# A change to a kernel

A Trainium2 kernel in raw Bass. Each change is traced through the code before it is run; then its result is given, and at the end why.

## The inputs

The reference program's inputs, by name, type and shape:

~~~text
L0_attn_x: float32 [1, 2048, 256]
L0_attn_wq_down: float32 [128, 256]
L0_attn_q_norm_w: float32 [128]
L0_attn_wq_up: float32 [2048, 128]
L0_attn_wq_rope: float32 [1024, 128]
L0_attn_wkv_down: float32 [64, 256]
L0_attn_kv_norm_w: float32 [64]
L0_attn_wkv_up: float32 [4096, 64]
L0_attn_wk_rope: float32 [64, 256]
L0_attn_wo: float32 [256, 2048]
L0_ffn_wq_gate: int32 [704, 256]
L0_ffn_s_gate: float32 [704]
L0_ffn_wq_up: int32 [704, 256]
L0_ffn_s_up: float32 [704]
L0_ffn_wq_down: int32 [256, 704]
L0_ffn_s_down: float32 [256]
L0_c: float32 [1, 256]
L0_wmod: float32 [256, 1536]
~~~

## The kernel

This version passes the check below. Parts that the changes do not touch are left out, as marked.

~~~python
from contextlib import ExitStack
import numpy as np
import concourse.bass as bass
from concourse import mybir
F32 = mybir.dt.float32
F32R = mybir.dt.float32r
BF16 = mybir.dt.bfloat16
I32 = mybir.dt.int32
ALU = mybir.AluOpType
ACT = mybir.ActivationFunctionType
AX = mybir.AxisListType
P = 128
S = 2048
D = 256
DH = D // P
H = 16
PAIRS = H // 2
NOPE, ROPE, VD = 128, 64, 128
QR, KR = 128, 64
HID = 704
HB = 6
TT = S // P
C = 512
NC = S // C
CB = C // P
HLAST = HID - (HB - 1) * P
ZERO_POINT = 128.0
NEG = -1.0e30
SCALE = float(1.0 / np.sqrt(NOPE + ROPE))
LN_EPS, RMS_EPS = 1e-5, 1e-6
UNITS = [CB * (c + 1) for c in range(NC)]
U0 = [sum(UNITS[:c]) for c in range(NC + 1)]
STEPS = U0[NC]
PIECES = 2 * STEPS
LEAD = 22
def in_place(nc, stack, name, shape, dt, dt_after):
    with nc.sbuf_tensor(f"{name}_first", shape, dt) as first:
        pass
    return first, stack.enter_context(nc.sbuf_tensor(name, shape, dt_after))
def build(nc, x, wq_down, q_norm_w, wq_up, wq_rope, wkv_down, kv_norm_w, wkv_up, wk_rope, wo,
          wq_gate, s_gate, wq_up_ffn, s_up, wq_down_ffn, s_down, cvec, wmod,
          ident_c, masks_c, rope_nat, rope_q, out):
    with ExitStack() as base:
        base.enter_context(nc.allow_non_contiguous_dma(reason="vectors of a few hundred elements laid over the partitions"))
        def sb(stack, name, shape, dt=F32):
            return stack.enter_context(nc.sbuf_tensor(name, shape, dt))
        def sem(name):
            return base.enter_context(nc.semaphore(name))
        ps = base.enter_context(nc.psum_tensor("ps", [P, 8, C], F32))
        wq_d = nc.dram_tensor("wq_scratch", (PAIRS, P, 2 * 2 * P), F32, kind="Internal").ap()
        o_d = nc.dram_tensor("o_scratch", (PAIRS, P, S), F32, kind="Internal").ap()
        l_d = nc.dram_tensor("l_scratch", (H, S), F32, kind="Internal").ap()
        ffn_d = nc.dram_tensor("ffn_scratch", (P, 3, DH * HB * P), F32, kind="Internal").ap()
        r_d = nc.dram_tensor("r_scratch", (H, S), F32, kind="Internal").ap()
        X = sb(base, "X", [P, TT, D])
# ... lines 56 to 60 left out
        WVO, WVL = in_place(nc, base, "WVO", [P, PAIRS, D], F32, F32R)
# ... lines 62 to 67 left out
        LP = sb(base, "LP", [P, 2, 2 * S // P])
        results_stored = [sem(f"results_stored_{c}") for c in range(NC)]
        def pair_rows(d, p):
            rows = d[2 * p:2 * p + 2, :] if isinstance(p, int) else d[bass.ds(2 * p, 2), :]
            return rows.rearrange("h (a n) -> (h a) n", n=2 * S // P)
# ... lines 73 to 75 left out
        with ExitStack() as early:
            FI, FW = [], []
# ... lines 78 to 82 left out
            FTD = sb(early, "ffn_down_t", [P, HB * D])
        attn_kept = base.enter_context(ExitStack())
        QT = [sb(attn_kept, n, [P, S], F32R) for n in ("qt_hi", "qt_lo")]
        K = [[sb(attn_kept, f"k{v}_{n}", [P, S], F32R) for n in ("hi", "lo")] for v in range(2)]
        KN = sb(attn_kept, "KN", [P, TT, 192])
        with ExitStack() as scratch:
            Z = sb(scratch, "Z", [P, TT, D])
            hT = sb(scratch, "hT", [P, DH, S])
            WU = sb(scratch, "WU", [P, H, QR])
            WKV = sb(scratch, "WKV", [P, 2 * H, KR])
            WR = sb(scratch, "WR", [P, PAIRS, QR])
            WO = sb(scratch, "WO", [P, DH, H * VD])
            WMOD = sb(scratch, "WMOD", [P, DH, 6 * D])
            WD = WVO
            WDT = sb(scratch, "WDT", [P, DH, D])
# ... lines 98 to 101 left out
            WQ = sb(scratch, "WQ", [P, PAIRS, 2, 2, P], F32R)
            fsc = sb(scratch, "fsc", [P, 2, HB])
            fsd = sb(scratch, "fsd", [P, 2, DH])
            PJ = Z
            SQ = WU[:, :, :].rearrange("p h r -> p (h r)")[:, 0:TT // 2 * 192].rearrange("p (t c) -> p t c", c=192)
# ... lines 107 to 109 left out
            FT = [FTD[:, :], FTh[:, 0:DH * HB * P], FTh[:, DH * HB * P:2 * DH * HB * P]]
# ... lines 111 to 119 left out
            def j_proj(k):
                return first_job["PROJ"] + k if k < TT // 4 else first_job["PROJ2"] + k - TT // 4
# ... lines 122 to 135 left out
            HT = TT // 2
            def emptied_count(job):
                return sum(1 for e in jobs[:job + 1] if e == jobs[job])
            def wait_emptied(e, job):
                e.wait_ge(emptied[jobs[job]], emptied_count(job))
            def by_half(k, hf):
                return rs[:, k, :].rearrange("p (s t) -> p s t", s=2)[:, :, HT * hf:HT * hf + HT]
            with nc.Block() as block:
# ... lines 144 to 170 left out
                def _(e):
# ... lines 172 to 191 left out
                    for hf in range(2):
# ... lines 193 to 197 left out
                        for o, (f0, f1, op) in enumerate(((cosn, sinn, ALU.subtract), (sinn, cosn, ALU.add))):
                            e.tensor_tensor(rope_tmp[:, 0, :, :], kr[:, :, :, 0], f0, ALU.mult).then_inc(pool_step, 1)
                            e.tensor_tensor(rope_tmp[:, 1, :, :], kr[:, :, :, 1], f1, ALU.mult).then_inc(pool_step, 1)
                            done += 2
                            e.wait_ge(pool_step, done)
                            for m in (0, 2):
                                last = e.tensor_tensor(kn[:, :, m, :, o], rope_tmp[:, 0, :, :], rope_tmp[:, 1, :, :], op)
# ... lines 205 to 209 left out
                def _(e):
# ... lines 211 to 247 left out
                    for k in range(3 * NC):
# ... lines 249 to 253 left out
                        else:
                            e.activation(hi, ps[:, (J_QK + k) % 8, :], ACT.Identity, scale=kvw[:, kind - 1:kind]).then_inc(qk_high, 1)
                    e.wait_ge(ffn_stored, 32)
                    for k in range(0, H // 2, 2):
# ... lines 258 to 264 left out
                def _(e):
                    steps = [0]
                    def settle(ins):
                        steps[0] += 1
                        ins.then_inc(dve_step, 1)
                        e.wait_ge(dve_step, steps[0])
                    v = nc.vector
                    def measure(hf):
                        for t in range(HT * hf, HT * hf + HT):
                            if t % 4 == 0:
                                e.wait_ge(x_landed[t // 4], 16)
                            last = v.bn_stats(st[:, t, :], X[:, t, :])
                        settle(last)
                        for t in range(HT * hf, HT * hf + HT):
                            last = v.bn_aggr(mv[:, t, :], st[:, t, :])
                        settle(last)
                        ts = slice(HT * hf, HT * hf + HT)
                        settle(v.tensor_scalar(rs[:, 2, ts], mv[:, ts, 1], LN_EPS, None, ALU.add))
                        v.reciprocal(rs[:, 0, ts], rs[:, 2, ts]).then_inc(var_rec, 1)
                    def refine(tmp, root, a):
                        settle(v.tensor_tensor(tmp, root, root, ALU.mult))
                        settle(v.tensor_tensor(tmp, tmp, a, ALU.mult))
                        settle(v.tensor_scalar(tmp, tmp, -0.5, 1.5, ALU.mult, ALU.add))
                        return v.tensor_tensor(root, root, tmp, ALU.mult)
                    def norm(hf):
                        e.wait_ge(std_ready, hf + 1)
                        ts = slice(HT * hf, HT * hf + HT)
                        settle(refine(rs[:, 0, ts], rs[:, 1, ts], rs[:, 2, ts]))
                        for t in range(HT * hf, HT * hf + HT):
                            v.tensor_scalar(Z[:, t, :], X[:, t, :], mv[:, t, 0:1], rs[:, 1, t:t + 1],
                                            ALU.subtract, ALU.mult).then_inc(z_ready, 1)
# ... lines 296 to 310 left out
                    v.tensor_scalar(scale1[:, 2:4], modc[:, 8:10], 1.0, None, ALU.add)
                    for n, k in enumerate((2, 5)):
                        g = modc[:, 2 * k:2 * k + 2]
                        v.tensor_scalar(small[:, 2 * n:2 * n + 2], g, 0.0, 2.0, ALU.is_ge, ALU.mult)
                        last = v.tensor_scalar(small[:, 4 + 2 * n:6 + 2 * n], g, -1.0, None, ALU.mult)
                    settle(last)
                    for n, k in enumerate((2, 5)):
                        g = modc[:, 2 * k:2 * k + 2]
                        v.tensor_scalar(small[:, 8 + 2 * n:10 + 2 * n], small[:, 2 * n:2 * n + 2], -1.0, None, ALU.add)
                        last = v.tensor_tensor(small[:, 12 + 2 * n:14 + 2 * n], g, small[:, 4 + 2 * n:6 + 2 * n], ALU.max)
                    settle(last)
                    settle(v.tensor_scalar(small[:, 16:20], small[:, 12:16], 0.25, None, ALU.max))
                    settle(v.tensor_tensor(gates[:, :], small[:, 16:20], small[:, 8:12], ALU.mult))
                    e.wait_ge(ident_landed, 16)
# ... lines 325 to 368 left out
                    for k in range(3 * NC):
                        e.wait_ge(qk_high, k + 1)
                        tg, kind = k // 3, k % 3
                        hi, lo = (t[:, C * tg:C * tg + C] for t in (QT if kind == 0 else K[kind - 1]))
                        full = ps[:, (J_QK + k) % 8, :]
                        if kind == 0:
                            v.tensor_tensor(lo, full, hi.bitcast(F32), ALU.subtract).then_inc(emptied["V"], 1)
                        else:
                            v.scalar_tensor_tensor(lo, full, kvw[:, kind - 1:kind], hi.bitcast(F32), ALU.mult, ALU.subtract).then_inc(emptied["V"], 1)
                    e.wait_ge(ffn_stored, 32)
                    for k in range(1, H // 2, 2):
# ... lines 380 to 386 left out
                def _(e):
                    t_ = nc.tensor
                    def bank(job):
                        if job >= 8:
                            wait_emptied(e, job - 8)
                        return ps[:, job % 8, :]
                    def project_tokens(ks):
                        for k in ks:
                            b = bank(j_proj(k))
                            if k % 2 == 0:
                                wait_emptied(e, J_ZT + 2 * (k // 2) + 1)
                            for n in range(2):
                                t = 2 * k + n
                                for a in range(DH):
                                    last = t_.matmul(b[:, D * n:D * n + D], hT[:, a, P * t:P * t + P], WDT[:, a, :], start=(a == 0), stop=(a == DH - 1))
                            last.then_inc(filled, 1)
# ... lines 403 to 409 left out
                    def modulation(b, columns):
                        for n in columns:
                            for a in range(DH):
                                last = t_.matmul(b[:, n:n + 1], WMOD[:, a, n * P:(n + 1) * P], cc[:, 4, a:a + 1], start=(a == 0), stop=(a == DH - 1))
                        last.then_inc(filled, 1)
# ... lines 415 to 456 left out
                    for k in range(3 * NC):
                        tg, kind = k // 3, k % 3
                        b = bank(J_QK + k)
                        for n in range(CB):
                            t = CB * tg + n
                            if kind == 0:
                                e.wait_ge(q_nat_ready[t // HT], t % HT + 1)
                            else:
                                e.wait_ge(kv_nat_ready, t + 1)
                                e.wait_ge(rope_nat_ready, 2 * (t // HT) + 2)
                            src = (PJ[:, t, 0:QR], KN[:, t, 64:192], KN[:, t, 0:128])[kind]
                            last = t_.transpose(b[:, P * n:P * n + P], src, ident[:, :])
                        last.then_inc(filled, 1)
# ... lines 470 to 485 left out
        with ExitStack() as work:
            WS = sb(work, "WS", [P, 2, 2, P], F32R)
            ropeT = sb(work, "ropeT", [P, 2, S])
            Qf = sb(work, "Qf", [P, 2, C])
            QH = sb(work, "QH", [P, NC, 2, C], F32R)
            QL = sb(work, "QL", [P, NC, 2, C], F32R)
            RF = sb(work, "RF", [P, C])
            RS = sb(work, "RS", [P, C])
            RC = sb(work, "RC", [P, C])
# ... lines 495 to 497 left out
            MB = sb(work, "MB", [P, 3, 2, C])
            PT = sb(work, "PT", [P, 4, 2, C])
            acc = sb(work, "acc", [P, 2, 2, C])
            weights_staged, tables_landed = sem("weights_staged"), [sem(f"tables_landed_{c}") for c in range(NC)]
            q_abs, q_rope = sem("q_abs_projected"), sem("q_rope_projected")
            q_abs_copied, rope_copied, rope_swapped, rope_mul, q_full = (
                sem("q_abs_copied"), sem("rope_copied"), sem("rope_swapped"), sem("rope_mul"), sem("q_full"))
            q_high, q_low = sem("q_high"), sem("q_low")
            piece_ready, piece_reduced, row_max, max_split = sem("piece_ready"), sem("piece_reduced"), sem("row_max"), sem("max_split")
            max_spread, shift_ready = sem("max_spread"), sem("shift_ready")
            scores_ready, shifted, probs_ready, probs_summed, probs_used = (
                sem("scores_ready"), sem("shifted"), sem("probs_ready"), sem("probs_summed"), sem("probs_used"))
            out_copied, sums_ready, sums_copied = sem("out_copied"), sem("sums_ready"), sem("sums_copied")
            pair_sums_landed, pair_inverted, inverses_stored = sem("pair_sums_landed"), sem("pair_inverted"), sem("inverses_stored")
            N0, O_BANK, MISC = 4, 6, 7
            MB_SLOT = [1, 2, 1, 0]
            FIRST_PROJECTED, FIRST_ROTATED = [0, 0, 4, 10], [0, 2, 6, 12]
            SPARE = [0, 1, 2, 3, O_BANK]
            def spare_bank(c, m):
                return SPARE[(2 * c + m) % len(SPARE)]
            MISC_AT = {
                3: [("max", 2, 0, 0)], 4: [("max", 2, 1, 0)], 5: [("sum", 0)],
                6: [("abs", 0)], 7: [("rope", 0)], 8: [("cos", 0)], 10: [("sin", 0)], 11: [("turn", 0)],
                12: [("abs", 1)], 13: [("sum", 1)], 14: [("rope", 1)], 15: [("cos", 1)], 17: [("sin", 1)], 18: [("turn", 1)],
                19: [("max", 3, 0, 0)], 20: [("max", 3, 1, 0)], 21: [("abs", 2)], 22: [("rope", 2)],
                23: [("max", 0, 0, 1)], 24: [("max", 0, 1, 1), ("cos", 2)], 26: [("sum", 2), ("sin", 2)], 27: [("turn", 2)],
                31: [("max", 1, 0, 1)], 32: [("max", 1, 1, 1)],
                34: [("abs", 3)], 35: [("rope", 3)], 36: [("cos", 3)], 37: [("sin", 3)], 38: [("turn", 3)], 39: [("sum", 3)],
            }
            TURN = ("cos", "sin", "turn")
            def step_of(u):
                d, u = divmod(u, STEPS)
                c = max(k for k in range(NC) if U0[k] <= u)
                return d, c, u - U0[c]
            def piece(w, k):
                d, c, j = step_of(w)
                i = 2 * j + k
                hd, r = divmod(i, CB * (c + 1))
                b, pc = divmod(r, c + 1)
                return d, c, i, hd, b, pc, C * pc, min(C, P * (CB * c + b + 1) - C * pc)
            def first_col(c, j):
                return P * max(0, j - CB * c)
            def wait(e, s, value):
                if not isinstance(value, int) or value > 0:
                    e.wait_ge(s, value)
            def job(p, c):
                return NC * p + c
            order = [ev for u in sorted(MISC_AT) for ev in MISC_AT[u] if ev[0] not in TURN]
            order_last = [ev for ev in order if ev[0] == "sum" or (ev[0] == "max" and not ev[3])]
            def wait_misc(e, p, ev, last_pair):
                evs = order_last if last_pair else order
                k = evs.index(ev)
                prev, q = (evs[k - 1], p) if k else (order[-1], p - 1)
                if k == 0 and isinstance(p, int) and p == 0:
                    e.wait_ge(shift_ready, 4)
                    return
                if prev[0] == "max":
                    wait(e, shift_ready, 2 * job(q + prev[3], prev[1]) + prev[2] + 1)
                elif prev[0] == "sum":
                    wait(e, sums_copied, job(q, prev[1]) + 1)
                elif prev[0] == "abs":
                    wait(e, q_abs_copied, 2 * job(q + 1, prev[1]) + 2)
                else:
                    wait(e, rope_copied, job(q + 1, prev[1]) + 1)
            def run_pairs(e, prologue, body):
                prologue()
                body(0, False)
                with e.Fori(1, PAIRS - 1) as p:
                    body(p, False)
                body(PAIRS - 1, True)
            with nc.Block() as block:
                @block.sync
                def _(e):
                    def stage(p):
                        src = wq_d[p, :, :] if isinstance(p, int) else wq_d[bass.ds(p, 1), :, :].rearrange("g p n -> p (g n)")
                        e.dma_start(WS[:, :, :, :].rearrange("p a m r -> p (a m r)").bitcast(F32), src).then_inc(weights_staged, 16)
                    def store(p, c):
                        e.wait_ge(out_copied, job(p, c) + 1)
                        cols = slice(C * c, C * c + C)
                        if isinstance(p, int):
                            o_dst, l_dst = o_d[p, :, cols], l_d[2 * p:2 * p + 2, cols]
                        else:
                            o_dst = o_d[bass.ds(p, 1), :, cols].rearrange("g p n -> p (g n)")
                            l_dst = l_d[bass.ds(2 * p, 2), cols]
                        e.dma_start(o_dst, Osb[:, c % 2, :]).then_inc(results_stored[c], 16)
                        e.wait_ge(sums_copied, job(p, c) + 1)
                        e.dma_start(l_dst, Lsb[0:64:32, c % 2, :]).then_inc(results_stored[c], 16)
                    def body(p, last):
                        if not last:
                            e.wait_ge(q_rope, job(p, NC - 1) + 1)
                            stage(p + 1)
                        first = isinstance(p, int) and p == 0
                        if not first:
                            load_sums(p)
                        for c in range(NC):
                            if c >= 2 and not last:
                                exchange(job(p + 1, c))
                            store(p, c)
                            if c == 0 and not first:
                                store_inverses(p)
                            if c < 2 and not last:
                                exchange(job(p + 1, c))
                    def exchange(g):
                        e.wait_ge(rope_copied, g + 1)
                        for o in range(2):
                            e.dma_start(RS[o:P:2, :], RF[1 - o:P:2, :]).then_inc(rope_swapped, 16)
                    def load_sums(p):
                        for c in range(NC):
                            e.wait_ge(results_stored[c], 32 * p)
                        e.dma_start(LP[:, 0, :], pair_rows(l_d, p - 1)).then_inc(pair_sums_landed, 16)
                    def store_inverses(p):
                        e.wait_ge(pair_inverted, p)
                        e.dma_start(pair_rows(r_d, p - 1), LP[:, 1, :]).then_inc(inverses_stored, 16)
                    def prologue():
                        stage(0)
                        for c in range(NC):
                            cols = slice(C * c, C * c + C)
                            e.dma_start(ropeT[:, :, cols], rope_q[:, :, cols].rearrange("k p n -> p k n")).then_inc(tables_landed[c], 16)
                        for c in range(NC):
                            exchange(c)
# ... lines 618 to 620 left out
                def _(e):
                    t_ = nc.tensor
                    def project(c, m, done, bank=MISC):
                        for k, (w, q) in enumerate(((0, 0), (0, 1), (1, 0))):
                            last = t_.matmul(ps[:, bank, :], WS[:, w, m, :], QT[q][:, C * c:C * c + C], start=(k == 0), stop=(k == 2))
                        last.then_inc(done, 1)
                    def spread_maxima(c, hd, g):
                        e.wait_ge(max_split, 2 * (g + 1))
                        for b in range(CB):
                            for part in range(2):
                                col = mhl[:, part, hd * CB + b:hd * CB + b + 1]
                                last = t_.matmul(ps[:, MISC, P * b:P * b + P], col.to_broadcast([P, P]), identb[:, :],
                                                 start=(part == 0), stop=(part == 1))
                        last.then_inc(max_spread, 1)
                    def sum_columns(p, c):
                        e.wait_ge(probs_summed, STEPS * p + U0[c + 1])
                        for hd in range(2):
                            last = t_.matmul(ps[32 * hd:32 * hd + 32, MISC, :], ones[:, 0:32], acc[:, c % 2, hd, :], start=True, stop=True)
                        last.then_inc(sums_ready, 1)
                    def misc(p, ev, last_pair):
                        kind, c = ev[0], ev[1]
                        if kind in TURN or last_pair and ev not in order_last:
                            return
                        wait_misc(e, p, ev, last_pair)
                        if kind == "max":
                            spread_maxima(c, ev[2], job(p + ev[3], c))
                        elif kind == "sum":
                            sum_columns(p, c)
                        else:
                            if kind == "abs":
                                e.wait_ge(weights_staged, 16 * (p + 2))
                            project(c, ("abs", "rope").index(kind), {"abs": q_abs, "rope": q_rope}[kind])
                    def max_pieces(p, w, last_pair):
                        for k in range(2):
                            d, c, i, hd, b, pc, key, width = piece(w, k)
                            if d and last_pair:
                                return
                            if i == 0:
                                e.wait_ge(q_high, job(p + d, c) + 1)
                            wait(e, piece_reduced, PIECES * p + 2 * w + k - 1)
                            diag = pc == c
                            last = t_.matmul(ps[:, N0 + k, 0:max(width, 2 * P)], QH[:, c, hd, P * b:P * b + P],
                                             K[hd][0][:, key:key + max(width, 2 * P)], start=True, stop=not diag)
                            if diag:
                                last = t_.matmul(ps[:, N0 + k, width - P:width], identb[:, :], maskb[:, 0, :], start=False, stop=True)
                            last.then_inc(piece_ready, 1)
                    def scores(p, u, last_pair):
                        d, c, j = step_of(u)
                        if d and last_pair:
                            return
                        if j == 0:
                            e.wait_ge(q_low, job(p + d, c) + 1)
# ... lines 673 to 676 left out
                        for hd in range(2):
                            b = 2 * (u % 2) + hd
                            for k, (w, q) in enumerate(((0, QH), (0, QL), (1, QH))):
                                last = t_.matmul(ps[:, b, xm:C], K[hd][w][:, P * j:P * j + P], q[:, c, hd, xm:C], start=(k == 0),
                                                 stop=(k == 2 and not masked))
                            if masked:
                                last = t_.matmul(ps[:, b, x0:x0 + P], identb[:, :], maskb[:, 1, :], start=False, stop=True)
                        last.then_inc(scores_ready, 1)
                    def weigh_values(p, u):
                        _, c, j = step_of(u)
                        e.wait_ge(probs_ready, STEPS * p + u + 1)
                        if j == 0:
                            wait(e, out_copied, job(p, c))
                        x0 = first_col(c, j)
                        for hd in range(2):
                            last = t_.matmul(ps[64 * hd:64 * hd + 64, O_BANK, x0:C], KN[:, j, 64:128], PT[:, u % 4, hd, x0:C],
                                             start=(j == 0), stop=(j == UNITS[c] - 1))
                        last.then_inc(probs_used, 1)
                    def body(p, last_pair):
                        for u in range(STEPS):
                            scores(p, u + 2, last_pair)
                            late = [ev for ev in MISC_AT.get(u, []) if ev == ("sum", 3)]
                            for ev in MISC_AT.get(u, []):
                                if ev not in late:
                                    misc(p, ev, last_pair)
                            max_pieces(p, u + LEAD, last_pair)
                            weigh_values(p, u)
                            for ev in late:
                                misc(p, ev, last_pair)
                    def project_first(c):
                        for m, done in enumerate((q_abs, q_rope)):
                            n = 2 * c + m - len(SPARE)
                            if n >= 0:
                                if n % 2 == 0:
                                    e.wait_ge(q_abs_copied, 2 * (n // 2) + 2)
                                else:
                                    e.wait_ge(rope_copied, n // 2 + 1)
                            project(c, m, done, spare_bank(c, m))
                    def prologue():
                        e.wait_ge(weights_staged, 16)
                        for w in range(LEAD):
                            for c in range(NC):
                                if w == FIRST_PROJECTED[c]:
                                    project_first(c)
                            max_pieces(0, w, False)
                            for c in range(2):
                                if w == U0[c + 1] + 1:
                                    for hd in range(2):
                                        wait(e, shift_ready, 2 * c + hd)
                                        spread_maxima(c, hd, c)
                        e.wait_ge(q_abs_copied, 2 * NC)
                        e.wait_ge(rope_copied, NC)
                        scores(0, 0, False)
                        scores(0, 1, False)
                    run_pairs(e, prologue, body)
                @block.vector
                def _(e):
                    v = nc.vector
                    def turn(part, c, g):
                        if part == "cos":
                            e.wait_ge(rope_copied, g + 1)
                            wait(e, q_full, 2 * g)
                            v.tensor_tensor(RC[:, :], RF[:, :], ropeT[:, 0, C * c:C * c + C], ALU.mult).then_inc(rope_mul, 1)
                        elif part == "sin":
                            e.wait_ge(rope_swapped, 32 * (g + 1))
                            v.tensor_tensor(RS[:, :], RS[:, :], ropeT[:, 1, C * c:C * c + C], ALU.mult).then_inc(rope_mul, 1)
                        else:
                            e.wait_ge(rope_mul, 2 * (g + 1))
                            wait(e, q_low, g)
                            v.tensor_tensor(Qf[64:128, 0, :], RC[64:128, :], RS[64:128, :], ALU.add).then_inc(q_full, 1)
                            v.tensor_tensor(Qf[0:64, 1, :], RC[0:64, :], RS[0:64, :], ALU.add).then_inc(q_full, 1)
                    def reduce_pieces(p, w, last_pair):
                        for k in range(2):
                            d, c, i, hd, b, pc, key, width = piece(w, k)
                            if d and last_pair:
                                return
                            e.wait_ge(piece_ready, PIECES * p + 2 * w + k + 1)
                            v.reduce_max(mp[:, c % 2, hd * CB + b, pc:pc + 1], ps[:, N0 + k, 0:width], AX.X).then_inc(piece_reduced, 1)
                        if i == 2 * UNITS[c] - 1:
                            split_maxima(PIECES * p + 2 * w + 2, c, job(p + d, c))
                    def split_maxima(pieces_done, c, g):
                        e.wait_ge(piece_reduced, pieces_done)
                        v.reduce_max(mrow[:, :], mp[:, c % 2, :, 0:c + 1], AX.X).then_inc(row_max, 1)
                        e.wait_ge(row_max, g + 1)
                        wait(e, max_spread, 2 * g)
                        v.tensor_copy(mhl[:, 0, :], mrow[:, :]).then_inc(max_split, 1)
                        e.wait_ge(max_split, 2 * g + 1)
                        v.tensor_tensor(mhl[:, 1, :], mrow[:, :], mhl[:, 0, :], ALU.subtract).then_inc(max_split, 1)
                    def shift(p, u, last_pair):
                        d, c, j = step_of(u)
                        if d and last_pair:
                            return
                        if j == 0:
                            e.wait_ge(shift_ready, 2 * job(p + d, c) + 2)
                        e.wait_ge(scores_ready, STEPS * p + u + 1)
                        wait(e, probs_used, STEPS * p + u - 3)
                        wait(e, probs_summed, STEPS * p + u - 3)
                        x0 = first_col(c, j)
                        b = 2 * (u % 2)
                        v.tensor_tensor(PT[:, u % 4, :, x0:C], ps[:, b:b + 2, x0:C], MB[:, MB_SLOT[c], :, x0:C], ALU.subtract).then_inc(shifted, 1)
                    def invert_sums(p):
                        e.wait_ge(pair_sums_landed, 16 * p)
                        wait(e, inverses_stored, 16 * (p - 1))
                        v.reciprocal(LP[:, 1, :], LP[:, 0, :]).then_inc(pair_inverted, 1)
                    def body(p, last_pair):
                        for u in range(STEPS):
                            if u == 3 and not (isinstance(p, int) and p == 0):
                                invert_sums(p)
                            shift(p, u + 2, last_pair)
                            reduce_pieces(p, u + LEAD, last_pair)
                            for ev in MISC_AT.get(u, []):
                                if ev[0] in TURN and not last_pair:
                                    turn(ev[0], ev[1], job(p + 1, ev[1]))
                    def prologue():
                        for w in range(LEAD):
                            if w in FIRST_ROTATED:
                                c = FIRST_ROTATED.index(w)
                                e.wait_ge(tables_landed[c], 16)
                                for part in TURN:
                                    turn(part, c, c)
                            reduce_pieces(0, w, False)
                        shift(0, 0, False)
                        shift(0, 1, False)
                    run_pairs(e, prologue, body)
                @block.scalar
                def _(e):
                    def copy_abs(g, bank=MISC):
                        e.wait_ge(q_abs, g + 1)
                        wait(e, q_low, g)
                        e.activation(Qf[0:64, 0, :], ps[0:64, bank, :], ACT.Copy).then_inc(q_abs_copied, 1)
                        e.activation(Qf[64:128, 1, :], ps[64:128, bank, :], ACT.Copy).then_inc(q_abs_copied, 1)
                    def copy_rope(g, bank=MISC):
                        e.wait_ge(q_rope, g + 1)
                        wait(e, q_full, 2 * g)
                        e.activation(RF[:, :], ps[:, bank, :], ACT.Copy).then_inc(rope_copied, 1)
                    def high_part(c, g):
                        e.wait_ge(q_abs_copied, 2 * (g + 1))
                        e.wait_ge(q_full, 2 * (g + 1))
                        e.activation(QH[:, c, :, :], Qf[:, :, :], ACT.Copy).then_inc(q_high, 1)
                    def copy_shift(c, hd, g):
                        e.wait_ge(max_spread, 2 * g + hd + 1)
                        e.activation(MB[:, MB_SLOT[c], hd, :], ps[:, MISC, :], ACT.Copy).then_inc(shift_ready, 1)
                    def wait_stored(p, c):
                        wait(e, results_stored[(c + 2) % NC], 32 * (p + c // 2))
                    def copy_sums(p, c):
                        g = job(p, c)
                        e.wait_ge(sums_ready, g + 1)
                        wait_stored(p, c)
                        e.activation(Lsb[:, c % 2, :], ps[0:64, MISC, :], ACT.Copy).then_inc(sums_copied, 1)
                    def copy_output(p, c):
                        g = job(p, c)
                        e.wait_ge(probs_used, STEPS * p + U0[c + 1])
                        wait_stored(p, c)
                        e.activation(Osb[:, c % 2, :], ps[:, O_BANK, :], ACT.Copy).then_inc(out_copied, 1)
                    def exponentials(p, u, last_pair):
                        d, c, j = step_of(u)
                        if d and last_pair:
                            return
                        e.wait_ge(shifted, STEPS * p + u + 1)
                        x0 = first_col(c, j)
                        e.activation(PT[:, u % 4, :, x0:C], PT[:, u % 4, :, x0:C], ACT.Exp, scale=SCALE).then_inc(probs_ready, 1)
                    def body(p, last_pair):
                        for u in range(STEPS):
                            for ev in MISC_AT.get(u, []):
                                if ev[0] == "abs" and not last_pair:
                                    copy_abs(job(p + 1, ev[1]))
                                if ev[0] == "rope" and not last_pair:
                                    copy_rope(job(p + 1, ev[1]))
                                if ev[0] == "max" and not (last_pair and ev[3]):
                                    copy_shift(ev[1], ev[2], job(p + ev[3], ev[1]))
                                if ev[0] == "sum" and ev[1] < NC - 1:
                                    copy_sums(p, ev[1])
                            exponentials(p, u + 2, last_pair)
                            for ev in MISC_AT.get(u, []):
                                if ev[0] == "turn" and not last_pair:
                                    high_part(ev[1], job(p + 1, ev[1]))
                            if u + 1 in U0:
                                c = U0.index(u + 1) - 1
                                copy_output(p, c)
                                if c == NC - 1:
                                    copy_sums(p, c)
                    def prologue():
                        for c in range(NC):
                            copy_rope(c, spare_bank(c, 1))
                            copy_abs(c, spare_bank(c, 0))
                            if c == 2:
                                copy_shift(0, 0, 0)
                                copy_shift(0, 1, 0)
                            high_part(c, c)
                        copy_shift(1, 0, 1)
                        copy_shift(1, 1, 1)
                        exponentials(0, 0, False)
                        exponentials(0, 1, False)
                    run_pairs(e, prologue, body)
                @block.gpsimd
                def _(e):
                    def low_part(c, g):
                        e.wait_ge(q_high, g + 1)
                        e.tensor_tensor(QL[:, c, :, :], Qf[:, :, :], QH[:, c, :, :].bitcast(F32), ALU.subtract).then_inc(q_low, 1)
                    def sum_probs(p, u, last_pair):
                        d, c, j = step_of(u)
                        if d and last_pair:
                            return
                        e.wait_ge(probs_ready, STEPS * p + u + 1)
                        wait(e, probs_summed, STEPS * p + u)
                        x0 = first_col(c, j)
                        a, pt = acc[:, c % 2, :, x0:C], PT[:, u % 4, :, x0:C]
                        if j == 0:
                            wait(e, sums_ready, job(p + d, c) - 1)
                            e.tensor_tensor(a, pt, ones[:, 0:1].unsqueeze(2).to_broadcast([P, 2, C]), ALU.mult).then_inc(probs_summed, 1)
                        else:
                            e.tensor_tensor(a, a, pt, ALU.add).then_inc(probs_summed, 1)
                    def body(p, last_pair):
                        for u in range(STEPS):
                            sum_probs(p, u + 2, last_pair)
                            for ev in MISC_AT.get(u, []):
                                if ev[0] == "turn" and not last_pair:
                                    low_part(ev[1], job(p + 1, ev[1]))
                    def prologue():
                        for c in range(NC):
                            low_part(c, c)
                        sum_probs(0, 0, False)
                        sum_probs(0, 1, False)
                    run_pairs(e, prologue, body)
        attn_kept.close()
        project_and_feed(nc, sb, sem, ps, X, ident, modc, scale1, st, mv, rs, WVO, WVL, LP, results_stored, pair_rows,
                         o_d, l_d, r_d, ffn_d, out)
def project_and_feed(nc, sb, sem, ps, X, ident, modc, scale1, st, mv, rs, WVO, WVL, LP, results_stored, pair_rows,
                     o_d, l_d, r_d, ffn_d, out):
    G = 2
    with ExitStack() as work:
        def full_then_low(name, shape):
            return in_place(nc, work, name, shape, F32, F32R)
        WVH = sb(work, "wvo_hi", [P, PAIRS, D], F32R)
        WTH = sb(work, "wt_hi", [P, 2, DH, HB * P], F32R)
        WTF, WTL = full_then_low("wt_lo", [P, 2, DH, HB * P])
        WDH = sb(work, "wdn_hi", [P, HB, D], F32R)
        WDF, WDL = full_then_low("wdn_lo", [P, HB, D])
        Z = sb(work, "Z2", [P, 2, CB, D])
        hH = sb(work, "hH", [P, DH, C], F32R)
        hF, hL = full_then_low("h_lo", [P, DH, C])
        SG = sb(work, "SG", [P, 2, C])
        AH = sb(work, "act_hi", [P, HB, C], F32R)
        AF, AL = full_then_low("act_lo", [P, HB, C])
        OF, OL = full_then_low("out_lo", [P, 2, PAIRS, C])
        OH = sb(work, "out_hi", [P, 2, PAIRS, C], F32R)
        RB = sb(work, "RB", [P, PAIRS, C])
# ... lines 924 to 937 left out
        NG = PAIRS // G
# ... lines 939 to 941 left out
                def load_outputs(c, g):
                    if c >= 2:
                        e.wait_ge(projected, 2 * (c - 1))
                    e.dma_start(OF[:, c % 2, G * g:G * g + G, :],
                                o_d[G * g:G * g + G, :, C * c:C * c + C].rearrange("g p n -> p g n")).then_inc(outputs_landed[c % 2][g], 16)
                def load_inverses(c, g):
                    if c:
                        e.wait_ge(normalised, NG * (c - 1) + g + 1)
                    for o in range(2):
                        src = r_d.rearrange("(g o) s -> o g s", o=2)[o, G * g:G * g + G, C * c:C * c + C].partition_broadcast(64)
                        e.dma_start(RB[64 * o:64 * o + 64, G * g:G * g + G, :], src).then_inc(inverses_landed[g], 16)
# ... lines 953 to 979 left out
                def low_outputs(c, g):
                    part = slice(G * g, G * g + G)
                    e.wait_ge(out_high, NG * c + g + 1)
                    e.tensor_tensor(OL[:, c % 2, part, :], OF[:, c % 2, part, :], OH[:, c % 2, part, :].bitcast(F32),
                                    ALU.subtract).then_inc(out_low, 1)
# ... lines 985 to 995 left out
                def root(c):
                    e.wait_ge(f_rec, c + 1)
                    e.activation(rs[:, 1, CB * c:CB * c + CB], rs[:, 0, CB * c:CB * c + CB], ACT.Sqrt).then_inc(f_root, 1)
                def high_outputs(c, g):
                    part = slice(G * g, G * g + G)
                    if c >= 2:
                        e.wait_ge(projected, 2 * (c - 1))
                    e.wait_ge(normalised, NG * c + g + 1)
                    e.activation(OH[:, c % 2, part, :], OF[:, c % 2, part, :], ACT.Copy).then_inc(out_high, 1)
                def high_act(c, hb):
                    e.wait_ge(act_ready, HB * c + hb + 1)
                    e.activation(AH[:, hb, :], AF[:, hb, :], ACT.Copy).then_inc(act_high, 1)
# ... lines 1008 to 1041 left out
                def settle(ins):
                    steps[0] += 1
                    ins.then_inc(f_step, 1)
                    e.wait_ge(f_step, steps[0])
                def normalise(c, g):
                    part = slice(G * g, G * g + G)
                    e.wait_ge(outputs_landed[c % 2][g], 16 * (c // 2 + 1))
                    e.wait_ge(inverses_landed[g], 32 * (c + 1))
                    ot = OF[:, c % 2, part, :]
                    v.tensor_tensor(ot, ot, RB[:, part, :], ALU.mult).then_inc(normalised, 1)
# ... lines 1052 to 1079 left out
                def low_act(c, hb):
                    e.wait_ge(act_high, HB * c + hb + 1)
                    v.tensor_tensor(AL[:, hb, :], AF[:, hb, :], AH[:, hb, :].bitcast(F32), ALU.subtract).then_inc(act_low, 1)
# ... lines 1083 to 1117 left out
                def project(c, halves=range(2)):
                    for k in halves:
                        if c == 1:
                            e.wait_ge(residual_added, k + 1)
                        elif c:
                            e.wait_ge(out_ready, 2 * (c - 2) + k + 1)
                        for m in range(2):
                            b = 2 * k + m
                            for g in range(PAIRS):
                                if b == 0 and g % G == 0:
                                    e.wait_ge(out_low, NG * c + g // G + 1)
                                cols = slice(P * b, P * b + P)
                                for n, (o, w) in enumerate(((OH, WVH), (OH, WVL), (OL, WVH))):
                                    last = t_.matmul(ps[:, 6 + k, D * m:D * m + D], o[:, c % 2, g, cols], w[:, g, :],
                                                     start=(g == 0 and n == 0), stop=(g == PAIRS - 1 and n == 2))
                        last.then_inc(projected, 1)
                def transpose_tokens(c):
                    e.wait_ge(f_z, c + 1)
                    if c:
                        e.wait_ge(h_full, DH * c)
                    for a in range(DH):
                        for n in range(CB):
                            last = t_.transpose(ps[:, a, P * n:P * n + P], Z[:, c % 2, n, P * a:P * a + P], ident[:, :])
                        last.then_inc(h_filled, 1)
# ... lines 1142 to 1180 left out
_INS = ["L0_attn_x", "L0_attn_wq_down", "L0_attn_q_norm_w", "L0_attn_wq_up", "L0_attn_wq_rope", "L0_attn_wkv_down",
        "L0_attn_kv_norm_w", "L0_attn_wkv_up", "L0_attn_wk_rope", "L0_attn_wo", "L0_ffn_wq_gate", "L0_ffn_s_gate",
        "L0_ffn_wq_up", "L0_ffn_s_up", "L0_ffn_wq_down", "L0_ffn_s_down", "L0_c", "L0_wmod"]
def shape_constants():
    inv = np.float32(1.0) / np.power(np.float32(10000.0), np.arange(0, ROPE, 2, dtype=np.float32) / np.float32(ROPE))
    angle = np.outer(np.arange(S, dtype=np.float32), inv.astype(np.float32)).astype(np.float32)
    cos, sin = np.cos(angle).astype(np.float32), np.sin(angle).astype(np.float32)
    row = np.arange(P)
    masks = np.stack([np.where(row[None, :] > row[:, None], NEG, 0.0), np.where(row[:, None] > row[None, :], NEG, 0.0)]).astype(np.float32)
    cosq = np.repeat(cos.T, 2, axis=0)
    sinq = np.repeat(sin.T, 2, axis=0) * np.tile([-1.0, 1.0], ROPE // 2)[:, None]
    rope_q = np.stack([np.concatenate([cosq, cosq]), np.concatenate([sinq, sinq])]).astype(np.float32)
    return {"ident": np.eye(P, dtype=np.float32), "masks": masks, "rope_nat": np.stack([cos, sin]), "rope_q": rope_q}
def kernel(**inputs):
# ... lines 1195 to 1200 left out
    for name, value in given:
        a = np.ascontiguousarray(value)
        arrays[f"in_{name}_dram"] = a
        args.append(nc.dram_tensor(f"in_{name}_dram", a.shape, _mybir.dt.from_np(a.dtype), kind="ExternalInput").ap())
    out = nc.dram_tensor("out_0_dram", (1, S, D), _mybir.dt.float32, kind="ExternalOutput").ap()
# ... lines 1206 to 1209 left out
~~~

## The check

Each version is built for the chip and then run in the instruction-level simulator with its race detector on. The run must end, and the outputs must be finite and agree with the reference within bounds. A version can fail by a data race, a semaphore race, a deadlock, NaN or inf, wrong values, a read of memory that it has not written, or a refusal by the build. The simulator fills memory that was never written with NaN and refuses most reads of bytes that still belong to an earlier tile. The race detector takes semaphore waits and drains, with what follows from them, as order. Queue order serves between TensorE's matmuls and transposes, except in the row-tile case below; on another engine it does not order a compute instruction's write after an earlier compute instruction's read, whatever the distance. It also counts as data races, when nothing orders them, two engines on one PSUM bank and 32-partition quadrant, reads included; two matmuls from different row tiles of one tiling mode into one bank and quadrant; and two Pool instructions in which different Q7 cores both read or both write the same 16 partitions, the cores being counted from each operand's start partition. A wait on an engine's compute instruction covers its earlier compute instructions. Most reads of SBUF or PSUM bytes last written under another tensor's name are refused, padding included.

## Change 1, to the kernel above

~~~diff
--- before.py
+++ after.py
@@ -517,12 +517,13 @@
                 return SPARE[(2 * c + m) % len(SPARE)]
             MISC_AT = {
                 3: [("max", 2, 0, 0)], 4: [("max", 2, 1, 0)], 5: [("sum", 0)],
-                6: [("abs", 0)], 7: [("rope", 0)], 8: [("cos", 0)], 10: [("sin", 0)], 11: [("turn", 0)],
-                12: [("abs", 1)], 13: [("sum", 1)], 14: [("rope", 1)], 15: [("cos", 1)], 17: [("sin", 1)], 18: [("turn", 1)],
-                19: [("max", 3, 0, 0)], 20: [("max", 3, 1, 0)], 21: [("abs", 2)], 22: [("rope", 2)],
-                23: [("max", 0, 0, 1)], 24: [("max", 0, 1, 1), ("cos", 2)], 26: [("sum", 2), ("sin", 2)], 27: [("turn", 2)],
+                6: [("rope", 0)], 7: [("abs", 0)], 8: [("cos", 0)], 9: [("sin", 0)], 10: [("turn", 0)], 12: [("split", 0)],
+                13: [("sum", 1)], 14: [("rope", 1)], 15: [("abs", 1)], 16: [("cos", 1)], 17: [("sin", 1)], 18: [("turn", 1)],
+                19: [("max", 3, 0, 0)], 20: [("max", 3, 1, 0), ("split", 1)],
+                21: [("rope", 2)], 22: [("abs", 2), ("cos", 2)], 23: [("max", 0, 0, 1)], 24: [("max", 0, 1, 1), ("sin", 2)],
+                25: [("turn", 2)], 26: [("sum", 2)], 27: [("split", 2)],
                 31: [("max", 1, 0, 1)], 32: [("max", 1, 1, 1)],
-                34: [("abs", 3)], 35: [("rope", 3)], 36: [("cos", 3)], 37: [("sin", 3)], 38: [("turn", 3)], 39: [("sum", 3)],
+                33: [("rope", 3)], 34: [("abs", 3), ("cos", 3)], 35: [("sin", 3)], 36: [("turn", 3)], 38: [("split", 3)], 39: [("sum", 3)],
             }
             TURN = ("cos", "sin", "turn")
             def step_of(u):
@@ -542,7 +543,7 @@
                     e.wait_ge(s, value)
             def job(p, c):
                 return NC * p + c
-            order = [ev for u in sorted(MISC_AT) for ev in MISC_AT[u] if ev[0] not in TURN]
+            order = [ev for u in sorted(MISC_AT) for ev in MISC_AT[u] if ev[0] in ("max", "sum", "abs", "rope")]
             order_last = [ev for ev in order if ev[0] == "sum" or (ev[0] == "max" and not ev[3])]
             def wait_misc(e, p, ev, last_pair):
                 evs = order_last if last_pair else order
@@ -639,7 +640,7 @@
                         last.then_inc(sums_ready, 1)
                     def misc(p, ev, last_pair):
                         kind, c = ev[0], ev[1]
-                        if kind in TURN or last_pair and ev not in order_last:
+                        if kind in TURN + ("split",) or last_pair and ev not in order_last:
                             return
                         wait_misc(e, p, ev, last_pair)
                         if kind == "max":
@@ -848,7 +849,7 @@
                                     copy_sums(p, ev[1])
                             exponentials(p, u + 2, last_pair)
                             for ev in MISC_AT.get(u, []):
-                                if ev[0] == "turn" and not last_pair:
+                                if ev[0] == "split" and not last_pair:
                                     high_part(ev[1], job(p + 1, ev[1]))
                             if u + 1 in U0:
                                 c = U0.index(u + 1) - 1
@@ -890,7 +891,7 @@
                         for u in range(STEPS):
                             sum_probs(p, u + 2, last_pair)
                             for ev in MISC_AT.get(u, []):
-                                if ev[0] == "turn" and not last_pair:
+                                if ev[0] == "split" and not last_pair:
                                     low_part(ev[1], job(p + 1, ev[1]))
                     def prologue():
                         for c in range(NC):
~~~

### Trace

1. Hunks in order.
   - `MISC_AT`: for each chunk, "rope" now comes before "abs" (6/7, 14/15, 21/22, 33/34), "turn" moves earlier (10, 18, 25, 36), and new ("split", c) events stand at 12, 20, 27, 38. This touches the PSUM bank MISC = 7, `WS`, `Qf`, `RF`, `RS`, `RC`, `QH`, `QL`.
   - `order`: the filter is now the four kinds that use bank MISC.
   - `misc`: "split" returns early on TensorE.
   - Scalar body: `high_part` runs at "split".
   - Pool body: `low_part` runs at "split".

2. Bank 7 hand-over. `order` becomes max2,0; max2,1; sum0; rope0; abs0; sum1; rope1; abs1; max3,0; max3,1; rope2; abs2; max0,0; max0,1; sum2; max1,0; max1,1; rope3; abs3; sum3. For rope0 in body p, prev is sum0, so `wait(e, sums_copied, job(p,0)+1)`. For abs0, prev is rope0, giving `rope_copied` at job(p+1,0)+1, with p = 0 giving 5. For sum1, prev is abs0, giving `q_abs_copied` at 2*job(p+1,0)+2 = 10 for p = 0. Four prologue rounds make 8, and pair 1 chunk 0 makes 10. The counts match. The Scalar body takes events from the same table in the same order, so bank 7 is handed over cleanly.

3. Does the split delay starve a consumer? `max_pieces(p, u+22)` enters the next pair at u = 18, needing `q_high` for chunk 0; split 0 stands at 12. Chunk 1 begins at w = 44, u = 22; split 1 is at 20. Chunk 2 begins at w = 52, u = 30; split 2 is at 27. Chunk 3 begins at w = 64, which is u = 2 of the next body; split 3 is at 38. `q_low` for next-pair chunk 0 is needed at u = 38, long after 12. At u = 20 Scalar first runs `exponentials(p, 22)`, whose scores TensorE issued at its own u = 20, before the u = 22 wait. No cycle appears.

4. Does DVE hang on the swap? `turn("sin")` waits `rope_swapped` 32*(g+1). For chunk 0 at u = 9, sync runs `store(p,0)` first, needing `out_copied` (u = 3) and `sums_copied` (u = 5), then `exchange`. Chunk 1 follows `store(p,1)`, with sum1 at 13 and sin at 17. Chunk 2's exchange precedes `store(p,2)` and sin is at 24. Chunk 3's exchange follows `store(p,2)`, with sum2 at 26 and sin at 35. All prerequisites are earlier.

5. Overwrites of `Qf`, `QH`, `QL`. `copy_abs(g)` and the turn wait `q_low` >= g; the split of the preceding chunk (38 of the previous body, 12, 20, 27) precedes abs at 7, 15, 22, 34. `high_part` for chunk 3 at u = 38 overwrites `QH[:, 3]`; the last scores reading it are at step 39, issued at u = 37, and Scalar has just waited `shifted` for step 40, which stands on `scores_ready` 41. For chunk 2 at u = 27, its scores ended at step 23. `high_part` itself waits both `q_abs_copied` and `q_full`. `low_part` waits `q_high` g+1, behind those same waits. These accesses are ordered.

6. `WS` being overwritten too early: sync's `stage(p + 1)` waits `q_rope` >= job(p, NC-1)+1. Earlier, rope3 came after abs3, so that wait covered both readers. Now abs3 is issued at u = 34, after rope3. Could the DMA overwrite `WS[:, :, 0, :]` under abs3? For p = 0 the readers are in `project_first`, whose order `(q_abs, q_rope)` is unchanged. For p >= 1, sync has first passed `store(p-1, 3)`, whose `e.wait_ge(out_copied, job(p-1,3)+1)` follows `probs_used` of step 39, a TensorE instruction after abs3. A wait on an engine's compute instruction covers its earlier compute instructions, so this direction is closed.

7. `WS` being read too early. The landing wait is in `misc`: `if kind == "abs": e.wait_ge(weights_staged, 16 * (p + 2))`. The call to `project` sits outside that condition, so "rope" has no such wait. Before the change abs0 at u = 6 waited, and rope0 at u = 7 inherited it. Now, in body(0):
   - u = 6: `misc(0, ("rope", 0))` waits only `sums_copied` >= 1, then `project(0, 1, q_rope)` reads `WS[:, 0, 1, :]` and `WS[:, 1, 1, :]`.
   - u = 7: `misc(0, ("abs", 0))` waits `weights_staged` >= 32, one project too late.
   The preceding wait on this semaphore in TensorE's stream is `e.wait_ge(weights_staged, 16)` in the prologue, which covers `stage(0)` only.

8. Does another chain order `stage(1)` before rope0 of body 0? Sync issues `stage(1)` once `q_rope` >= 4, then goes on to `store(0, 0)`. `sums_copied` 1 comes from Scalar's `copy_sums(0,0)`, which waits `sums_ready` 1 and `wait_stored(0,0)`, a value of 0, hence no wait. `sums_ready` depends on `probs_summed`. None depends on a DMA of sync's body. The Trainium skill's DMA page says completion is not FIFO per issuing engine and that only the full completion count shows that data landed. No other engine waits `weights_staged` in the printed code.

9. A middle trip, p = 3: rope0 reads weights for pair 4 and needs `weights_staged` 80. TensorE has last passed 64, in body 2. `invert_sums(3)` on DVE at u = 3 waits `pair_sums_landed` 48, whose DMA sync issues after `stage(4)`. The final non-last trip, p = 6, needs 128 and has 112. Body 7 skips rope0 through `order_last`. The `weights_staged` wait comes after rope0 in seven bodies. The lines left out of `scores` cannot be inspected; nothing printed there involves `WS`.

10. Weighing. The bank order, progress and the Q buffers hold. The fault is the DMA write of `WS` by `stage(1)` against the rope0 matmuls' read in body 0, unordered since the wait is tied to "abs" while "rope" goes first. In a timed run the DMA may well land long before u = 6, so values may come out right, but the detector counts waits, not time. `WS` was already written under its own name by `stage(0)`, so no unwritten read precedes this. The forecast is a data race on `WS`, met first in body 0 at u = 6.

Verdict before the run: it fails with a data race (chance of passing: 4 in 100).

### Result

The version failed with a data race.

~~~text
RaceCondition: Single-core race (core 0)
READ(WS) without proper synchronization with prior op WRITE(WS) that updates weights_staged to 32, but this READ only waited on weights_staged >= 16. The prior op is SDMA packets on HWDGE queue of SP (qSPDynamicHW) engines 0,1,2,3,4,5,6,7,8,9,10,11,12,13,14,15 (#31 on engine 0).
Prior Instruction I-982 :  SP DMACopy wait:S[q_rope_projected]>=4 out=[dt.float32@WS_set:[[512, 128], [1, 512]]] in=[dt.float32@wq_scratch_set+65536:[[512, 128], [1, 512]]] queue=qSPDynamicHW mode=Copy oob_is_err=True cce_op=AluOpType.bypass single_packet=False ant_dge_precooked=True  update:S[weights_staged]+=16
Current Instruction I-1477 :  PE Matmult wait:S[sums_copied]>=1 out=[dt.float32@ps_set+3584:[[4096, 128], [1, 512]]] in=[dt.float32r@qt_hi_set:[[2048, 128], [1, 512]], dt.float32r@WS_set+128:[[512, 128], [1, 128]]] start_tensor_calc=True stop_tensor_calc=False tile_size=(128, 128) tile_position=(0, 0) 
~~~

## Trying a fix

Step 7 found it. `I-982` is `stage(1)`, raising `weights_staged` to 32; `I-1477` is the first matmul of rope0 in body 0, writing bank 7 (`ps_set+3584`) and reading `WS_set+128` after `sums_copied` >= 1. TensorE had waited only `weights_staged` >= 16, since the landing wait is tied to "abs".

~~~diff
--- before.py
+++ after.py
@@ -649,5 +649,5 @@
                             sum_columns(p, c)
                         else:
-                            if kind == "abs":
+                            if kind == "rope":
                                 e.wait_ge(weights_staged, 16 * (p + 2))
                             project(c, ("abs", "rope").index(kind), {"abs": q_abs, "rope": q_rope}[kind])
~~~

Each rope0 now waits for 32, 48 and so on up to 128 before reading `WS`, and abs0 follows it in TensorE's stream. The wait stays at u = 6, and `stage(p + 1)` needs only the previous round's projections and stores, so no cycle appears. The remaining risk is a second fault behind the first: `stage` still watches `q_rope` while abs3 now comes after rope3, covered for later pairs by the wait on `out_copied`. Chance of passing: 90 in 100.

The patched version passed the check.

The run confirms that with the landing wait on "rope" the check passes; the patched version was not run on a chip. The patch cures the fault, since abs follows rope on TensorE's queue, and gives up nothing of the change. "needs only the previous round's projections and stores" is too narrow: sync has by then also passed waits on `rope_copied` and, from `stage(3)` on, `pair_inverted`. No printed place needs another mend.

## Why change 1 failed

The rule that decides the case is in the Trainium skill's DMA page: only the full completion count shows that the data has landed. Before the change abs 0 stood at step 6 and rope 0 at step 7, so rope took over the abs wait on the same queue.

A chip is exposed too. In body 0 nothing printed but elapsed time keeps TensorE from reading the old pair's weights, or some of each, with no error; whether a given run would was not tried on a chip.

The trace in hindsight. The forecast was right, by the true cause. Step 7 decided it. Step 9's values recount: 80 against 64 for p = 3, 128 against 112 for p = 6, seven bodies in which the `weights_staged` wait comes after rope0; without the wait, the bodies beyond body 0 were not run.

Step 1 is false in one place: "turn" moves earlier (10, 18, 25, 36). Chunk 1's turn was at 18 before and stays there; only chunks 0, 2 and 3 move, from 11, 27 and 38. Nothing later rests on it.

Steps 7 and 8 speak of printed code only, and the message confirms that no other order existed for this pair. It does not settle steps 2 to 6, but the patched version keeps the same table and buffers and passed, so the check found no fault there. That includes step 6, whose wait on `out_copied` is enough to keep `stage` behind abs 3.

To carry over. When a change swaps two events on one queue that share a buffer, check whether the DMA wait is tied to the kind of event that used to come first, and compare the value already waited for with the value the new first reader needs.
